# A change to a kernel

A Trainium2 kernel in raw Bass for eight cores. Each change is traced through the code before it is run; then its result is given, and at the end why.

## The inputs

From the reference program:

~~~python
kernel_name = 'mk_seq_postln_d1_jaxref_1024_f1c22a'
~~~

The reference program's inputs, by name, type and shape, before any split over the cores:

~~~text
L0_attn_src: float32 [2, 8192, 1024]
L0_attn_ln1_g: float32 [1024]
L0_attn_ln1_b: float32 [1024]
L0_attn_ln2_g: float32 [1024]
L0_attn_ln2_b: float32 [1024]
L0_attn_W1: float32 [1024, 4096]
L0_attn_b1: float32 [4096]
L0_attn_W2: float32 [4096, 1024]
L0_attn_b2: float32 [1024]
L0_ffn_Wg: float32 [8, 1024]
L0_ffn_bg: float32 [8]
L0_ffn_w1: float32 [8, 2048, 1024]
L0_ffn_w2: float32 [8, 1024, 1024]
~~~

## The kernel

This version passes the check below. Parts that the changes do not touch are left out, as marked.

~~~python
import numpy as np
import ml_dtypes
import concourse.bass as bass
import concourse.mybir as mybir
from concourse.bass_utils import run_bass_kernel_spmd
F32 = mybir.dt.float32
BF16 = mybir.dt.bfloat16
I32 = mybir.dt.int32
U32 = mybir.dt.uint32
AF = mybir.ActivationFunctionType
ALU = mybir.AluOpType
AX = mybir.AxisListType
NCORES = 8
T = 2048
HALO = 256
TH = T + 2 * HALO
D = 1024
DC = 8
H = 16
S = 8192
DFF = 4096
NHC = DFF // 128
NT = T // 128
NKT = TH // 128
NB = NT // 2
E = 8
MDFF = 2048
LN_EPS = 1e-5
CAP = 640
CT = CAP // 128
CH = CAP // 2
NSLOT = E * CAP
ROW = 1088
BIG = 4096.0
W_CT = 512
W_F = 520
W_S = 528
W_T = 536
PRE = (1, 4)
NOS = 5
SBUF_BASE = 16512
SBUF_END = 229376 - 64
class Ctr:
    def __init__(self, nc, name):
        self.h = nc.alloc_semaphore(name)
        self.n = 0
    def inc(self, instr, k=1):
        instr.then_inc(self.h, k)
        self.n += k
        return (self.h, self.n)
    def now(self):
        return (self.h, self.n)
class Bump:
    def __init__(self, lo, hi):
        self.at, self.hi = lo, hi
    def take(self, nbytes):
        o = (self.at + 31) // 32 * 32
        self.at = o + nbytes
        assert self.at <= self.hi, (self.at, self.hi)
        return o
class Builder:
    def __init__(self):
        nc = self.nc = bass.Bass("TRN2", target_bir_lowering=False)
        assert nc.sbuf_base <= SBUF_BASE, nc.sbuf_base
        self.te, self.ve, self.se, self.sy, self.ge = nc.tensor, nc.vector, nc.scalar, nc.sync, nc.gpsimd
# ... lines 66 to 75 left out
    def wait(self, eng, *toks):
        for tok in toks:
            if tok is None:
                continue
            h, n = tok
            key = (eng.engine, id(h))
            if self.seen.get(key, 0) >= n:
                continue
            self.seen[key] = n
            eng.wait_ge(h, n)
    def dram(self):
        nc = self.nc
        def ext(name, shape, dt=F32):
            return nc.dram_tensor(name, shape, dt, kind="ExternalInput").ap()
        self.d_srcP = ext("srcP", [TH, D])
        self.d_w1 = ext("w1", [D, DFF])
        self.d_w2 = ext("w2", [DFF, D])
        self.d_b1T = ext("b1T", [128, NHC])
        self.d_rows = ext("rows", [5, D])
        self.d_bg = ext("bg", [1, E])
# ... lines 96 to 103 left out
        self.d_out = nc.dram_tensor("out", [T, D], F32, kind="ExternalOutput").ap()
        self.d_y = nc.dram_tensor("y_d", [T, D], F32, kind="Internal").ap()
        self.d_acc = nc.dram_tensor("acc_d", [T, D], F32, kind="Internal").ap()
        self.d_pw1 = nc.dram_tensor("pw1_d", [len(PRE), 128, DC, MDFF], BF16, kind="Internal").ap()
        self.d_pw2 = nc.dram_tensor("pw2_d", [len(PRE), 128, DC, D], BF16, kind="Internal").ap()
        self.d_xg = nc.dram_tensor("xg_d", [NSLOT, ROW // 2], I32, kind="Internal").ap()
    def sbuf(self):
        nc = self.nc
        def at(name, shape, dt, off):
            return nc.alloc_sbuf_tensor_at(name, shape, dt, offset=off).ap()
        cb = Bump(SBUF_BASE, SBUF_BASE + 4352)
        def con(name, shape, dt):
            n = int(np.prod(shape[1:])) * (2 if dt == BF16 else 4)
            return at(name, shape, dt, cb.take(n))
        self.IDENT = con("ident_s", [128, 128], BF16)
        self.TRI = con("tri_s", [128, 2, 128], BF16)
        self.SUT = con("sut_s", [128, 128], BF16)
        self.ONESB = con("onesb_s", [128, 128], BF16)
        self.WG = con("wg_s", [128, DC, E], F32)
        self.WGC = con("wgc_s", [128, DC, 2 * E], BF16)
        self.BG = con("bg_s", [128, E], F32)
        self.B1T = con("b1t_s", [128, NHC], F32)
        self.MISC = con("misc_s", [128, 48], F32)
        self.VONES = con("vones_s", [128, NKT], BF16)
# ... lines 128 to 149 left out
        g["oh"] = con("g_oh", [128, 2, E], F32)
        g["ohm"] = con("g_ohm", [128, 2, E], F32)
        g["ind"] = con("g_ind", [128, E], BF16)
        g["df"] = con("g_df", [128, 1], F32)
        g["ex"] = con("g_ex", [128, 1], F32)
        g["w"] = con("g_w", [128, 2], F32)
        g["ow"] = con("g_ow", [128, 2, E], F32)
        g["sl"] = con("g_sl", [128, E], F32)
        g["so"] = con("g_so", [128, 2, E], F32)
        g["sf"] = con("g_sf", [128, 2], F32)
        self.SI = [con(f"si{k}_s", [128, 2], I32) for k in range(2)]
        W1O = SBUF_BASE + 4352
        W2O = W1O + 65536
        RO = W2O + 65536
        self.W1 = at("w1_s", [128, DC, DFF], BF16, W1O)
        self.W2 = at("w2_s", [128, NHC, D], BF16, W2O)
        nb = Bump(RO, SBUF_END)
        u01 = nb.take(2 * 4096)
        g1o = nb.take(4096)
        b1o = nb.take(4096)
        self.G1 = at("g1_s", [128, D], F32, g1o)
        self.B1 = at("b1_s", [128, D], F32, b1o)
        self.UBF = at("ubf", [128, D], BF16, nb.take(2048))
        RA = nb.at
        a = Bump(RA, SBUF_END)
        self.SRCB = at("srcb", [128, 7, DC, 128], BF16, a.take(7 * 2048))
        self.VTOK = at("vtok", [128, 7, 8, 130], BF16, a.take(7 * 2080))
        sfo = a.take(7 * 4096)
        self.SF = at("sf", [128, 7, D], F32, sfo)
        x = Bump(W2O + 49152, W2O + 65536)
        self.ES = at("es", [128, 4, 1280], BF16, x.take(4 * 2560))
        self.TMP = at("tmpa", [128, 2, 256], F32, x.take(2 * 1024))
        self.ONESF = at("onesf_s", [1, 128], F32, x.take(512))
        self.IDENTF = at("identf_s", [128, 128], F32, x.take(512))
        b = Bump(RA, SBUF_END)
        self.HQ = at("hq", [128, NHC, 256], BF16, b.take(16384))
        u3 = b.take(4096)
        self.B2F = at("b2f_s", [3, D], F32, u3)
        self.HII = [at(f"hi{k}", [128, ROW // 2], I32, b.take(ROW * 2)) for k in range(2)]
        self.HI = [x.bitcast(BF16) for x in self.HII]
        self.LO = at("lo", [128, D], BF16, b.take(2048))
        self.G2 = at("g2_s", [128, D], F32, b.take(4096))
        self.B2L = at("b2l_s", [128, D], F32, b.take(4096))
        self.SB = [at(f"sb{k}", [128, D], F32, b.take(4096)) for k in range(2)]
        assert u3 + 4096 + 2 * 2176 + 2048 <= sfo and b.at <= sfo + 4 * 4096
        b.at = sfo + 4 * 4096
        self.UT = at("ut", [128, DC, 256], BF16, b.take(4096))
        u2 = b.take(4096)
        self.U = [at("u0", [128, D], F32, u01), at("u1", [128, D], F32, u01 + 4096),
                  at("u2", [128, D], F32, u2), at("u3", [128, D], F32, u3)]
        hto = b.take(2048)
        self.HT = at("ht", [128, DC, 128], BF16, hto)
        self.UBF1 = at("ubf1", [128, D], BF16, hto)
        self.B2R = at("b2r_s", [3, D], BF16, b.take(2048))
        assert b.at == sfo + 7 * 4096
        self.W1E = [at(f"w1e{k}", [128, DC, MDFF], BF16, W1O + 32768 * k) for k in range(2)]
        self.W2E = [at(f"w2e{k}", [128, DC, D], BF16, W2O + 16384 * k) for k in range(2)]
        w = Bump(W2O + 32768, W2O + 65536)
        self.XT = [at(f"xt{k}", [128, DC, CAP], BF16, w.take(DC * CAP * 2)) for k in range(2)]
        self.AB = at("ab", [128, DC, CAP], BF16, w.take(DC * CAP * 2))
        c = Bump(RO, SBUF_END)
        self.XGI = [at(f"xgs{k}", [128, CT, ROW // 2], I32, c.take(CT * ROW * 2)) for k in range(2)]
        self.GA = [at(f"ga{k}", [128, D], F32, c.take(4096)) for k in range(8)]
        self.OS = [at(f"os{k}", [128, D], F32, c.take(4096)) for k in range(NOS)]
        self.SG = [at(f"sg{k}", [128, CAP], BF16, x.take(CAP * 2)) for k, x in enumerate((w, c))]
        self.XGS = [x.bitcast(BF16) for x in self.XGI]
        self.XGF = [x.bitcast(F32) for x in self.XGI]
        f = Bump(RO, SBUF_END)
        self.FX = at("fx", [128, 4, D], BF16, f.take(8192))
        self.FY = at("fy", [128, 4, D], F32, f.take(16384))
        self.FXT = at("fxt", [128, DC, 512], BF16, f.take(8192))
        self.FA = at("fa", [128, DC, 512], BF16, f.take(8192))
        self.FSG = at("fsg", [128, 512], BF16, f.take(1024))
        self.FO = at("fo", [128, D], F32, f.take(4096))
        self.PS = nc.alloc_psum_tensor("ps", [128, 8, 512], F32).ap()
        self.PSB = self.PS.bitcast(BF16)
    def sems(self):
        nc = self.nc
        self.sT, self.sV, self.sS, self.sP = (Ctr(nc, "s_" + x) for x in "tvsp")
        self.cC = Ctr(nc, "c_const")
        self.cI = Ctr(nc, "c_ident")
        self.cF = [Ctr(nc, f"c_f{k}") for k in range(3)]
        self.cB2 = Ctr(nc, "c_b2")
        self.cPW = [Ctr(nc, f"c_pw{k}") for k in range(len(PRE))]
        self.cSF = [Ctr(nc, f"c_sf{k}") for k in range(7)]
        self.cYS = [Ctr(nc, f"c_ys{k}") for k in range(3)]
        self.cW1 = Ctr(nc, "c_w1")
        self.cW2 = [Ctr(nc, f"c_w2{k}") for k in range(3)]
        self.cG1 = Ctr(nc, "c_g1")
        self.cG2 = Ctr(nc, "c_g2")
        self.cU = [Ctr(nc, f"c_u{k}") for k in range(4)]
        self.cAC = [Ctr(nc, f"c_ac{k}") for k in range(4)]
        self.cSB = [Ctr(nc, f"c_sb{k}") for k in range(2)]
        self.cXI = Ctr(nc, "c_xi")
        self.cSC = [Ctr(nc, f"c_sc{k}") for k in range(2)]
        self.cE1 = [Ctr(nc, f"c_e1{k}") for k in range(2)]
        self.cE2 = [Ctr(nc, f"c_e2{k}") for k in range(2)]
        self.cD1 = [Ctr(nc, f"c_d1{k}") for k in range(2)]
        self.cD2 = [Ctr(nc, f"c_d2{k}") for k in range(2)]
        self.cXG = [Ctr(nc, f"c_xg{k}") for k in range(2)]
        self.cGA = [Ctr(nc, f"c_ga{k}") for k in range(8)]
        self.cGS = [Ctr(nc, f"c_gs{k}") for k in range(8)]
        self.cOS = [Ctr(nc, f"c_os{k}") for k in range(NOS)]
    def preload_set(self, name):
        from concourse.hw_specs import get_activation_tables
        names = list(get_activation_tables(self.nc.m.arch).keys())
        self.se.add_instruction(mybir.InstLoadActFuncSet(
            name=self.nc.get_next_instruction_name(), act_func_set_id=names.index(name),
            ins=[], outs=[]))
    def stats(self, k, src):
        ve, sV = self.ve, self.sV
        ve.bn_stats(self.ST[k][:, 0:6], src[:, 0:512])
        self.wait(ve, sV.inc(ve.bn_stats(self.ST[k][:, 6:12], src[:, 512:1024])))
        self.wait(ve, sV.inc(ve.bn_aggr(self.MV[k], self.ST[k])))
        return sV.inc(ve.tensor_scalar_add(self.VE[k], self.MV[k][:, 1:2], LN_EPS))
    def rstd(self, k, v_ve):
        self.wait(self.ge, v_ve)
        return self.sP.inc(self.ge.tensor_tensor(self.RS[k], self.VE[k], self.MH, ALU.pow))
    def key_blocks(self, kts, hp, n, bank, col):
        mm = None
        for x, kt in enumerate(kts):
            for j in range(n):
                c = col + 128 * (n * x + j)
                mm = self.te.matmul(self.PSB[:, bank, c:c + 128], self.VTOK[:, kt % 7, hp + j, 1:129], self.IDENT,
                                    is_transpose=True, start=True, stop=True)
        return self.sT.inc(mm)
    def key_copy(self, eng, ctr, kts, hp, n, bank, col, *toks):
        self.wait(eng, *toks)
        k = len(kts)
        dst = self.SRCB[:, kts[0] % 7:kts[0] % 7 + k, hp:hp + n, :]
        src = self.PSB[:, bank, col:col + 128 * n * k].rearrange("p (k c n) -> p k c n", k=k, c=n)
        return ctr.inc(eng.tensor_copy(dst, src) if eng is self.ve else eng.copy(dst, src))
    def load_sf(self, kt, *free):
        sy = self.sy
        self.wait(sy, *free)
        self.sf_tok[kt] = self.cSF[kt % 7].inc(
            sy.dma_start(out=self.SF[:, kt % 7], in_=self.d_srcP[128 * kt:128 * kt + 128, :]), 16)
    def build_v(self, kt, *free):
        ge, sl = self.ge, kt % 7
        self.wait(ge, *free)
        self.wait(ge, self.sf_tok[kt], self.v_const)
        ge.tensor_copy(self.VTOK[:, sl, :, 0:130:129], self.VONES[:, kt:kt + 1].unsqueeze(1).broadcast_to([128, 8, 2]))
        self.vt_tok[kt] = self.sP.inc(ge.tensor_copy(
            self.VTOK[:, sl, :, 1:129], self.SF[:, kt % 7].rearrange("p (c n) -> p c n", c=8)))
    def load_w(self, i):
        if i < 8:
            r = self.d_w1.rearrange("(c p) n -> p c n", p=128)
            self.w1_tok = self.cW1.inc(self.ge.dma_start(out=self.W1[:, i, :], in_=r[:, i, :]), 16)
        else:
            j = 4 * (i - 8)
            r = self.d_w2.rearrange("(c p) n -> p c n", p=128)
            g = max(0, i - 13)
            self.w2_tok[g] = self.cW2[g].inc(self.ge.dma_start(out=self.W2[:, j:j + 4, :], in_=r[:, j:j + 4, :]), 16)
    def prologue(self):
        te, ve, se, sy, ge = self.te, self.ve, self.se, self.sy, self.ge
        self.k_tok, self.sf_tok, self.vt_tok, self.w2_tok = {}, {}, {}, {}
        rows = self.d_srcP[0:640, :].rearrange("(k p) n -> p k n", p=128)
        PARTS = ((0, 2), (2, 4), (4, 8))
        def load_part(x):
            lo, hi = (128 * h for h in PARTS[x])
            return self.cF[x].inc(sy.dma_start(out=self.SF[:, 0:5, lo:hi], in_=rows[:, :, lo:hi]), 16)
        d_f = [load_part(0)]
        v_ident = self.cI.inc(sy.dma_start(out=self.IDENT, in_=self.d_ident), 16)
        d_f.append(load_part(1))
        self.cC.inc(sy.dma_start(out=self.VONES, in_=self.d_vones), 16)
        self.v_const = self.cC.inc(sy.dma_start(out=self.TRI, in_=self.d_tri), 16)
        d_f.append(load_part(2))
        for kt in range(5):
            self.sf_tok[kt] = d_f[2]
        for kt in (5, 6):
            self.load_sf(kt)
        def cast(eng, ctr, x, k0, k1):
            h0, h1 = PARTS[x]
            self.wait(eng, d_f[x])
            return ctr.inc(eng.tensor_copy(
                self.VTOK[:, k0:k1, h0:h1, 1:129],
                self.SF[:, k0:k1, 128 * h0:128 * h1].rearrange("p k (c n) -> p k c n", n=128)))
        ve.memset(self.ONESF, 1.0)
        ve.memset(self.ONESB, 1.0)
        ve.memset(self.MH, -0.5)
        ve.memzero(self.CZ)
        ve.memset(self.CO, 1.0)
        v_a = cast(ve, self.sV, 0, 0, 3)
        p_a = cast(ge, self.sP, 0, 3, 5)
        self.wait(ve, v_ident)
        v_id = self.sV.inc(ve.tensor_copy(self.IDENTF, self.IDENT))
        self.preload_set("exp_and_others")
        p_b = cast(ge, self.sP, 1, 0, 5)
        self.wait(ge, self.v_const)
        p_one = self.sP.inc(ge.tensor_copy(self.VTOK[:, 0:5, :, 0:130:129],
                                           self.VONES[:, 0:5].unsqueeze(2).unsqueeze(3).broadcast_to([128, 5, 8, 2])))
        self.va_tok = (v_a, p_one)
        for kt in range(5):
            self.vt_tok[kt] = cast(ge, self.sP, 2, kt, kt + 1)
        for kt in (7, 8):
            self.load_sf(kt, v_a, self.vt_tok[kt - 7])
        self.build_v(5)
        self.wait(te, v_a, v_ident)
        t0 = self.key_blocks((0, 1, 2), 0, 2, 0, 0)
        self.wait(te, p_a)
        t1 = self.key_blocks((3, 4), 0, 2, 1, 0)
        k_a = (self.key_copy(se, self.sS, (0, 1, 2), 0, 2, 0, 0, t0), self.key_copy(ve, self.sV, (3, 4), 0, 2, 1, 0, t1))
        self.wait(te, *k_a)
        t = self.sT.inc(te.matmul(self.PS[:, 5, :], self.SRCB[0:64, 2, 0, :], self.SRCB[0:64, 0:4, 0, :],
                                  start=True, stop=True))
        self.wait(te, p_b)
        t0 = self.key_blocks((0, 1, 2), 2, 2, 6, 0)
# ... lines 357 to 361 left out
        def offset():
            self.wait(te, v_m, v_id)
            t = self.sT.inc(te.matmul(self.PS[0:1, 5, 0:128], self.MROW, self.IDENTF, is_transpose=True,
                                      start=True, stop=True))
            self.wait(ve, t)
            v = self.sV.inc(ve.tensor_reduce(self.MROW[0:1, :], self.PS[0:1, 5, 0:128], AX.X, ALU.max))
            self.wait(te, v)
            t = self.sT.inc(te.matmul(self.PS[:, 5, 0:1], self.ONESF, self.MROW[0:1, :], start=True, stop=True))
            self.wait(ve, t)
            return self.sV.inc(ve.tensor_scalar(self.NEGM, self.PS[:, 5, 0:1], -1.0, 24.0, ALU.mult, ALU.add))
        self.offset = offset
    def attention(self):
        te, ve, se, sy, ge = self.te, self.ve, self.se, self.sy, self.ge
        sT, sV, sS, sP = self.sT, self.sV, self.sS, self.sP
        PS, ES = self.PS, self.ES
        NU = NT * 8
        t_qk, t_pv, s_ex, v_mk, v_ev, t_kb, p_ad = {}, {}, {}, {}, {}, {}, {}
        self.wait(ve, self.v_const)
        tri = self.TRI.unsqueeze(1).broadcast_to([128, 2, 2, 128])
        def qk(n):
            i, hp = divmod(n, 8)
# ... lines 383 to 390 left out
            for j, hf in ((4, 0), (1, 1), (0, 0), (2, 1), (1, 0), (3, 1), (2, 0), (4, 1), (3, 0), (0, 1)):
# ... lines 392 to 394 left out
                mm = te.matmul(PS[:, b0 + col // 512, col % 512:col % 512 + 128],
                               self.SRCB[64 * hf:64 * hf + 64, (i + j) % 7, hp, :],
                               self.SRCB[64 * hf:64 * hf + 64, (i + 2) % 7, hp, :],
                               start=True, stop=True)
                if t_e4 is None:
                    t_e4 = sT.inc(mm)
            t_qk[n] = sT.inc(mm)
        def ex(n):
            b0 = 3 * (n % 2)
            self.wait(se, t_qk[n])
            if n >= 4:
                self.wait(se, t_pv[n - 4])
            src = bass.AP(PS.tensor, PS.offset + 512 * b0, [[4096, 128], [896, 2], [1, 640]])
            s_ex[n] = sS.inc(se.activation(ES[:, n % 4, :].rearrange("p (h k) -> p h k", h=2), src, AF.Exp,
                                           bias=self.NEGM))
        def second_half(x):
            kts = ((0, 1), (2, 3), (4,))[x]
            self.wait(te, self.vt_tok[4], *(self.k_b if x == 0 else self.k_c))
            t = self.key_blocks(kts, 4, 4, 7, 0)
            self.k_c = (self.key_copy(ve, sV, kts, 4, 4, 7, 0, t),)
        def key_part(n):
            i, hp = divmod(n, 8)
            kt = i + 5
            if hp % 2 or kt >= NKT:
                return
            h0, nk = ((0, 0), (0, 3), (3, 3), (6, 2))[hp // 2] if i == 0 else (hp, 2)
            if nk:
                self.wait(te, self.vt_tok[kt])
                t_kb[group(n)] = h0, nk, self.key_blocks((kt,), h0, nk, 6 + group(n) % 2, 520)
        def mask(n):
            self.wait(ve, s_ex[n])
            e = bass.AP(ES.tensor, ES.offset + (n % 4) * 1280, [[5120, 128], [640, 2], [512, 2], [1, 128]])
            v_mk[n] = sV.inc(ve.tensor_mul(e, e, tri))
        def group(n):
            i, hp = divmod(n, 8)
            return 4 * i + hp // 2
        def pv(n):
            i, hp = divmod(n, 8)
# ... lines 433 to 453 left out
        def load_consts():
            for out, in_ in ((self.SUT, self.d_sut), (self.B1T, self.d_b1T), (self.MISC, self.d_misc),
                             (self.WG, self.d_wgT.rearrange("(c p) e -> p c e", p=128)),
                             (self.BG, self.d_bg.broadcast_to([128, E]))):
                self.c2_tok = self.cG1.inc(sy.dma_start(out=out, in_=in_), 16)
            self.cG1.inc(sy.dma_start(out=self.G1, in_=self.d_rows[0:1, :].broadcast_to([128, D])), 16)
            self.g1_tok = self.cG1.inc(sy.dma_start(out=self.B1, in_=self.d_rows[1:2, :].broadcast_to([128, D])), 16)
        def evict(n):
            i, hp = divmod(n, 8)
            if hp % 2 == 0:
                return
            g = group(n)
            bank, k, nh = 6 + g % 2, g % 2, 4
# ... lines 467 to 539 left out
        self.p_attn = p_ad[4 * NT - 1]
    def load_u(self, t, *free):
        sy = self.sy
        self.wait(sy, self.ys_tok[t], *free)
        self.u_tok[t] = self.cU[t % 4].inc(sy.dma_start(out=self.U[t % 4], in_=self.d_y[128 * t:128 * t + 128, :]), 16)
    def load_sb(self, t, *free):
        sy = self.sy
        self.wait(sy, *free)
        self.sbl_tok[t] = self.cSB[t % 2].inc(
            sy.dma_start(out=self.SB[t % 2], in_=self.d_srcP[HALO + 128 * t:HALO + 128 * t + 128, :]), 16)
    def add_sb(self, t):
        ve = self.ve
        self.wait(ve, self.sbl_tok[t], self.g2_tok)
        self.v_sba[t] = self.sV.inc(ve.tensor_add(self.SB[t % 2], self.SB[t % 2], self.B2L))
    def prep_steps(self, t):
        ve, sV = self.ve, self.sV
        k, u = t % 2, self.U[t % 4]
        def half(x):
            self.wait(ve, self.u_tok[t])
            self.v_bs = sV.inc(ve.bn_stats(self.ST[k][:, 6 * x:6 * x + 6], u[:, 512 * x:512 * x + 512]))
        def moments():
            self.wait(ve, self.v_bs)
            self.wait(ve, sV.inc(ve.bn_aggr(self.MV[k], self.ST[k])))
            self.p_r1[t] = self.rstd(k, sV.inc(ve.tensor_scalar_add(self.VE[k], self.MV[k][:, 1:2], LN_EPS)))
        def centre():
            self.wait(ve, self.g1_tok)
            self.v_c1 = sV.inc(ve.scalar_tensor_tensor(u, u, self.MV[k][:, 0:1], self.G1, ALU.subtract, ALU.mult))
        def scale():
            self.wait(ve, self.v_c1, self.p_r1[t])
            self.v_u[t] = sV.inc(ve.scalar_tensor_tensor(u, u, self.RS[k], self.B1, ALU.mult, ALU.add))
        return [lambda: half(0), lambda: half(1), moments, centre, scale]
    def prep(self, t):
        for go in self.prep_steps(t):
            go()
    def prep_cast(self, t, eng=None, ctr=None, *free):
        eng, ctr = eng or self.se, ctr or self.sS
        self.wait(eng, self.v_u[t], self.t_ut.get(t - 1), self.vt_tok[NKT - 1], *free)
        dst, src = self.UBF1 if t == 1 else self.UBF, self.U[t % 4]
        self.s_ub[t] = ctr.inc(eng.copy(dst, src) if eng is self.se else eng.tensor_copy(dst, src))
    def transpose8(self, src, *toks, bank=3):
        te = self.te
        self.wait(te, *toks)
        if bank == 3:
            self.wait(te, self.x_bank3)
        mm = None
        for dc in range(DC):
            mm = te.matmul(self.PSB[:, bank, 128 * dc:128 * dc + 128], src[:, 128 * dc:128 * dc + 128], self.IDENT,
                           is_transpose=True, start=True, stop=True)
        return self.sT.inc(mm)
    def prep_ut(self, t, *free, bank=3):
        se = self.se
        self.t_ut[t] = self.transpose8(self.UBF1 if t == 1 else self.UBF, self.s_ub[t], bank=bank)
        self.wait(se, self.t_ut[t], *free)
        c = 128 * (t % 2)
        self.s_ut[t] = self.sS.inc(
            se.copy(self.UT[:, :, c:c + 128], self.PSB[:, bank, :].rearrange("p (c n) -> p c n", c=DC)))
        if bank == 3:
            self.x_bank3 = self.s_ut[t]
    def post(self, t):
        ve, se, sy, sV = self.ve, self.se, self.sy, self.sV
        k, u = 2 + t % 2, self.U[t % 4]
        b = 4 + 2 * (t % 2)
        self.wait(ve, self.t_f2[t], self.s_ub[t])
        self.v_f2[t] = sV.inc(ve.tensor_add(u, u, self.PS[:, b:b + 2, :].rearrange("p b n -> p (b n)")))
        self.wait(ve, self.v_f2[t])
        p = self.rstd(k, self.stats(k, u))
        self.wait(ve, sV.inc(ve.scalar_tensor_tensor(u, u, self.MV[k][:, 0:1], self.G2, ALU.subtract, ALU.mult)))
        self.wait(ve, p, self.v_sba[t])
        self.v_sb[t] = sV.inc(ve.scalar_tensor_tensor(u, u, self.RS[k], self.SB[t % 2], ALU.mult, ALU.add))
        self.wait(ve, self.v_sb[t])
        p = self.rstd(k, self.stats(k, u))
        self.wait(ve, p)
        self.v_x1[t] = sV.inc(ve.tensor_scalar(u, u, self.MV[k][:, 0:1], self.RS[k], ALU.subtract, ALU.mult))
        self.wait(sy, self.v_x1[t])
        self.ac_tok[t] = self.cAC[t % 4].inc(sy.dma_start(out=self.d_acc[128 * t:128 * t + 128, :], in_=u), 16)
        if t + 2 < NT:
            self.load_sb(t + 2, self.v_sb[t])
    def hi_cast(self, t):
        se = self.se
        self.wait(se, self.v_x1[t], self.sc_tok.get(t - 2), self.xi_tok if t % 2 else None)
        self.s_hi[t] = self.sS.inc(se.copy(self.HI[t % 2][:, 0:D], self.U[t % 4]))
    def low(self, t):
        ve = self.ve
        self.wait(ve, self.s_hi[t], self.t_lo.get(t - 1))
        self.v_lo[t] = self.sV.inc(ve.tensor_sub(self.LO, self.U[t % 4], self.HI[t % 2][:, 0:D]))
    def gate_hi(self, t):
        se = self.se
        tok = self.transpose8(self.HI[t % 2], self.s_hi[t])
        self.wait(se, tok, self.t_glo.get(t - 1))
        self.x_bank3 = self.s_ht[t] = self.sS.inc(
            se.copy(self.HT, self.PSB[:, 3, :].rearrange("p (c n) -> p c n", c=DC)))
    def gate_lo(self, t):
        te, se = self.te, self.se
        self.wait(te, self.s_ht[t], self.v_cum.get(t - 1))
        mm = None
        for dc in range(DC):
            mm = te.matmul(self.PS[:, 2, 0:16], self.HT[:, dc, :], self.WGC[:, dc, :], start=(dc == 0), stop=False)
        t_h = self.sT.inc(mm)
        self.t_lo[t] = tok = self.transpose8(self.LO, self.v_lo[t])
        self.wait(se, tok, t_h)
        self.x_bank3 = self.s_lt[t] = self.sS.inc(
            se.copy(self.HT, self.PSB[:, 3, :].rearrange("p (c n) -> p c n", c=DC)))
    def gate_mm(self, t):
        te, ve, se, sV = self.te, self.ve, self.se, self.sV
        g, PS = self.G, self.PS
        self.wait(te, self.s_lt[t])
        mm = None
        for dc in range(DC):
            mm = te.matmul(PS[:, 2, 0:8], self.HT[:, dc, :], self.WGC[:, dc, 0:8], start=False, stop=(dc == DC - 1))
        self.t_glo[t] = self.sT.inc(mm)
        w = lambda ins: self.wait(ve, sV.inc(ins))
        iota = self.MISC[:, 0:16].rearrange("p (a e) -> p a e", a=2)
        self.wait(ve, self.t_glo[t])
        w(ve.tensor_add(g["l1"], PS[:, 2, 8:16], self.BG))
        w(ve.tensor_add(g["lg"], PS[:, 2, 0:8], g["l1"]))
        w(ve.max(g["srt"], g["lg"]))
        sV.inc(ve.tensor_sub(g["df"], g["srt"][:, 1:2], g["srt"][:, 0:1]))
        v_df = sV.now()
        self.wait(se, v_df)
        s_ex = self.sS.inc(se.activation(g["ex"], g["df"], AF.Exp))
        w(ve.max_index(g["ix"], g["srt"], g["lg"]))
        w(ve.tensor_copy(g["ixf"], g["ix"][:, 0:2]))
        w(ve.tensor_tensor(g["oh"], iota, g["ixf"].unsqueeze(2).broadcast_to([128, 2, E]), ALU.is_equal))
        v_ind = sV.inc(ve.tensor_add(g["ind"], g["oh"][:, 0, :], g["oh"][:, 1, :]))
        sV.inc(ve.tensor_tensor(g["mm"][:, 0:1], g["ixf"][:, 0:1], g["ixf"][:, 1:2], ALU.min))
        w(ve.tensor_tensor(g["mm"][:, 1:2], g["ixf"][:, 0:1], g["ixf"][:, 1:2], ALU.max))
        w(ve.tensor_tensor(g["ohm"], iota, g["mm"].unsqueeze(2).broadcast_to([128, 2, E]), ALU.is_equal))
        hii = self.HII[t % 2]
        hif = hii.bitcast(F32)
        self.wait(ve, self.sc_tok.get(t - 2), self.xi_tok if t % 2 else self.v_hi0)
        sV.inc(ve.tensor_scalar(hii[:, W_F:W_F + 16].rearrange("p (a e) -> p a e", a=2), g["ohm"],
                                self.MISC[:, 32 + t:33 + t], BIG, ALU.mult, ALU.add))
        sV.inc(ve.tensor_scalar(hii[:, W_T:W_T + 1], self.MISC[:, 32 + t:33 + t], BIG, None, ALU.add))
        self.wait(ve, s_ex)
        w(ve.tensor_scalar_add(g["df"], g["ex"], 1.0))
        w(ve.reciprocal(g["w"][:, 0:1], g["df"]))
        w(ve.tensor_mul(g["w"][:, 1:2], g["ex"], g["w"][:, 0:1]))
        w(ve.tensor_mul(g["ow"], g["oh"], g["w"].unsqueeze(2).broadcast_to([128, 2, E])))
        w(ve.tensor_add(self.CTALL[:, t, :], g["ow"][:, 0, :], g["ow"][:, 1, :]))
        sV.inc(ve.tensor_copy(hif[:, W_CT:W_CT + 8], self.CTALL[:, t, :]))
        self.v_ind[t] = v_ind
    def gate_cnt(self, t):
        te, ve, ge, sV = self.te, self.ve, self.ge, self.sV
        g, PS = self.G, self.PS
        hii = self.HII[t % 2]
        w = lambda ins: self.wait(ve, sV.inc(ins))
        self.wait(te, self.v_ind[t])
        te.matmul(PS[:, 2, 16:24], self.SUT, g["ind"], start=True, stop=True)
        t_c = self.sT.inc(te.matmul(PS[:, 2, 24:32], self.ONESB, g["ind"], start=False, stop=True,
                                    skip_group_check=True))
        self.wait(ve, t_c)
        w(ve.tensor_add(g["sl"], PS[:, 2, 16:24], self.BASEC))
        self.v_cum[t] = sV.inc(ve.tensor_add(self.BASEC, PS[:, 2, 24:32], self.BASEC))
        w(ve.tensor_mul(g["so"], g["oh"], g["sl"].unsqueeze(1).broadcast_to([128, 2, E])))
        w(ve.tensor_reduce(g["sf"], g["so"], AX.X, ALU.add))
        v_si = sV.inc(ve.tensor_copy(self.SI[t % 2], g["sf"]))
        self.wait(ge, v_si, self.s_hi[t], self.xi_tok)
        for a in range(2):
            self.sc_tok[t] = self.cSC[t % 2].inc(ge.indirect_dma_start(
                out=self.d_xg, out_offset=bass.IndirectOffsetOnAxis(ap=self.SI[t % 2][:, a:a + 1], axis=0),
                in_=hii, in_offset=None, bounds_check=self.r_slot, oob_is_err=False), 16)
    def ffn(self):
        te, ve, se, sy, ge = self.te, self.ve, self.se, self.sy, self.ge
# ... lines 703 to 715 left out
        self.cB2.inc(sy.dma_start(out=self.B2F, in_=self.d_rows[4:5, :].broadcast_to([3, D])), 16)
# ... lines 717 to 743 left out
        def clear_lists():
            self.wait(se, v_in)
            self.xi_tok = self.cXI.inc(se.dma_start(
                out=self.d_xg.rearrange("(t p) c -> p t c", p=128),
                in_=self.HII[1].unsqueeze(1).broadcast_to([128, NSLOT // 128, ROW // 2])), 16)
        self.wait(te, self.w1_tok)
        precast = self.precast_list()
        s_h = {}
        for b in range(NB):
            ta, tb = 2 * b, 2 * b + 1
            pa, pb = ta - 2, tb - 2
            na, nb = ta + 2, tb + 2
            more = b + 1 < NB
            self.wait(te, self.s_ut[ta], self.s_ut[tb])
            for hc in range(NHC):
                n = b * NHC + hc
                bank = n % 2
                if n >= 2:
                    self.wait(te, s_h[n - 2])
                mm = None
                for dc in range(DC):
                    mm = te.matmul(self.PS[:, bank, 0:256], self.W1[:, dc, 128 * hc:128 * hc + 128], self.UT[:, dc, :],
                                   start=(dc == 0), stop=(dc == DC - 1))
                t1 = sT.inc(mm)
                self.wait(se, t1)
                s_h[n] = sS.inc(se.activation(self.HQ[:, hc, :], self.PS[:, bank, 0:256], AF.Relu,
                                              bias=self.B1T[:, hc:hc + 1]))
                self.t_f1end = t1
                if b == 0 and hc == 26:
                    clear_lists()
                if b > 0:
                    if hc == 0:
                        self.post(pb)
                    if hc == 1:
                        self.gate_hi(pa)
                    if hc == 4:
                        self.gate_lo(pa)
                    if hc == 10:
                        self.gate_mm(pa)
                    if hc == 12:
                        self.hi_cast(pb)
                    if hc == 14:
                        self.gate_cnt(pa)
                        self.low(pb)
                    if hc == 15:
                        self.gate_hi(pb)
                    if hc == 18:
                        self.gate_lo(pb)
                    if hc == 21:
                        self.gate_mm(pb)
                    if hc == 25:
                        self.gate_cnt(pb)
                    if hc == 28:
                        self.add_sb(ta)
                        self.add_sb(tb)
                    if hc == 26:
                        for go in precast[2 * b - 2:2 * b]:
                            go()
                    if more and hc == 2:
                        self.load_u(na, self.ac_tok[pa], self.s_hi[pa], self.v_lo[pa])
                    if more and hc == 15:
                        self.load_u(nb, self.ac_tok[pb], self.s_hi[pb], self.v_lo[pb])
                if more and hc == 22:
                    self.prep(na)
            self.wait(te, self.w2_tok[0], v_b2, self.v_attn)
            if not more:
                self.early_expert_loads()
            for k, t in enumerate((ta, tb)):
                if t >= 2:
                    self.wait(te, self.v_f2[t - 2])
                if k == 1:
                    if b == 0:
                        self.add_sb(0)
                        self.add_sb(1)
                    self.post(ta)
                for hf in range(2):
                    te.matmul(self.PS[:, 4 + 2 * k + hf, :], self.ONESB[0:3, :], self.B2R[:, 512 * hf:512 * hf + 512],
                              start=True, stop=False)
                mm = None
                for hc in range(NHC):
                    self.wait(te, s_h[b * NHC + hc], self.w2_tok[max(0, hc // 4 - 5)])
                    for hf in range(2):
                        mm = te.matmul(self.PS[:, 4 + 2 * k + hf, :], self.HQ[:, hc, 128 * k:128 * k + 128],
                                       self.W2[:, hc, 512 * hf:512 * hf + 512], start=False, stop=(hc == NHC - 1))
                    if more and k == 0:
                        if hc == 2:
                            self.prep_cast(na)
                        if hc == 8:
                            self.prep_ut(na, self.t_f1end)
                            self.prep(nb)
                        if hc == 20:
                            self.prep_cast(nb)
                        if hc == 27:
                            self.prep_ut(nb)
                    if k == 1:
                        if hc == 22:
                            self.hi_cast(ta)
                            self.low(ta)
                        if not more and hc == 25:
                            self.gate_hi(ta)
                        if not more and hc == 28:
                            self.gate_lo(ta)
                self.t_f2[t] = sT.inc(mm)
        ta, tb = NT - 2, NT - 1
        self.post(tb)
        self.gate_mm(ta)
        self.hi_cast(tb)
        self.low(tb)
        self.gate_hi(tb)
        self.gate_cnt(ta)
        self.gate_lo(tb)
        self.gate_mm(tb)
        self.gate_cnt(tb)
        self.t_f2end = self.t_f2[NT - 1]
    def early_expert_loads(self):
        self.e1_tok, self.e2_tok = {}, {}
        for go in self.load_w1e(0, self.t_f1end):
            go()
    def precast_list(self):
        ge = self.ge
        def part(x, w, lo, hi):
            def go():
                src, dst = ((self.d_mw1, self.d_pw1), (self.d_mw2, self.d_pw2))[w]
                self.pw_tok[x] = self.cPW[x].inc(ge.dma_start(
                    out=dst[x][:, lo:hi, :],
                    in_=src[PRE[x]].rearrange("(c p) n -> p c n", p=128)[:, lo:hi, :]), 16)
            return go
        self.pw_tok = {}
        out = []
        for x in range(len(PRE)):
            out += [part(x, 0, 0, 4), part(x, 0, 4, 8), part(x, 1, 0, 8)]
        return out
    def moe_entry(self):
        nc = self.nc
        te, ve, se, sy, ge = self.te, self.ve, self.se, self.sy, self.ge
        sV = self.sV
        g = self.G
        self.preload_set("silu_and_others")
        self.wait(ve, sV.now())
        self.wait(ve, sV.inc(ve.tensor_sub(g["sl"], self.BASEC, self.MISC[:, 24:32])))
        self.wait(ve, sV.inc(ve.tensor_reduce(g["df"], g["sl"], AX.X, ALU.max)))
        v_fl = sV.inc(ve.tensor_scalar(self.FLAG, g["df"], float(CAP), None, ALU.is_gt))
        for eng in (te, ve, se, sy, ge):
            self.wait(eng, v_fl)
        over = nc.values_load(self.FLAG[0:1, 0:1], min_val=0, max_val=1, skip_runtime_bounds_check_because="written as 0 or 1 by is_gt")
        with nc.If(over > 0):
            saved = dict(self.seen)
            self.dense()
            self.seen = saved
        with nc.Else():
            self.sparse()
    def load_w1e(self, e, *free):
        if e in PRE:
            self.wait(self.sy, self.pw_tok[PRE.index(e)], *free)
            self.e1_tok[e] = self.cE1[e % 2].inc(
                self.sy.dma_start(out=self.W1E[e % 2], in_=self.d_pw1[PRE.index(e)]), 16)
            return []
        def part(c):
            def go():
                self.wait(self.ge, *free)
                self.e1_tok[e] = self.cD1[e % 2].inc(self.ge.dma_start(
                    out=self.W1E[e % 2][:, c:c + 2, :],
                    in_=self.d_mw1[e].rearrange("(c p) n -> p c n", p=128)[:, c:c + 2, :]), 16)
            return go
        return [part(c) for c in (0, 2, 4, 6)]
    def load_w2e(self, e, *free):
        if e in PRE:
            self.wait(self.sy, self.pw_tok[PRE.index(e)], *free)
            self.e2_tok[e] = self.cE2[e % 2].inc(
                self.sy.dma_start(out=self.W2E[e % 2], in_=self.d_pw2[PRE.index(e)]), 16)
            return
        self.wait(self.ge, *free)
        self.e2_tok[e] = self.cD2[e % 2].inc(self.ge.dma_start(
            out=self.W2E[e % 2], in_=self.d_mw2[e].rearrange("(c p) n -> p c n", p=128)), 16)
    def sparse(self):
        te, ve, se, sy, ge = self.te, self.ve, self.se, self.sy, self.ge
        sT, sV, sS, sP = self.sT, self.sV, self.sS, self.sP
        PS, PSB = self.PS, self.PSB
        xg_tok, ga_tok, gs_tok, os_tok = {}, {}, {}, {}
        t_xt, s_xt, t_w1, t_w2, v_y, v_o = {}, {}, {}, {}, {}, {}
        end_b = (self.t_f2end, self.v_cum[NT - 1], self.s_lt[NT - 1], self.sc_tok[NT - 1], self.sc_tok[NT - 2],
                 *(self.ac_tok[t] for t in range(NT - 4, NT)))
        def load_xg(e, *free):
            self.wait(sy, *free)
            xg_tok[e] = self.cXG[e % 2].inc(sy.dma_start(
                out=self.XGI[e % 2],
                in_=self.d_xg[CAP * e:CAP * e + CAP, :].rearrange("(t p) c -> p t c", p=128)), 16)
        load_xg(0, *end_b)
        self.wait(ge, xg_tok[0], *end_b)
        self.load_w2e(0)
        self.load_w1e(1)
        self.load_w2e(1)
        load_xg(1)
        self.wait(ve, *end_b)
        v0 = None
        for k in range(8):
            v0 = sV.inc(ve.memset(self.GA[k], 0.0))
        ring_a = [[], []]
        ring_b = [[], []]
        na = nb = 0
        def transposes(e, t):
            nonlocal nb
            r = nb % 2
            nb += 1
            bank = 4 + 2 * r
            self.wait(te, xg_tok[e], *ring_b[r])
            if e == 0 and t == 0:
                self.wait(te, *end_b)
            if t == 0 and e >= 2:
                self.wait(te, t_w1[e - 2])
            mm = None
            for dc in range(DC):
                mm = te.matmul(PSB[:, bank, 128 * dc:128 * dc + 128], self.XGS[e % 2][:, t, 128 * dc:128 * dc + 128],
                               self.IDENT, is_transpose=True, start=True, stop=True)
            t_xt[e, t] = sT.inc(mm)
            xt, src = self.XT[e % 2][:, :, 128 * t:128 * t + 128], PSB[:, bank, :].rearrange("p (c n) -> p c n", c=DC)
            if e == 0 and t % 2:
                self.wait(ve, t_xt[e, t])
                s_xt[e, t] = sV.inc(ve.tensor_copy(xt, src))
            else:
                self.wait(se, t_xt[e, t])
                s_xt[e, t] = sS.inc(se.copy(xt, src))
            ring_b[r] = [s_xt[e, t]]
        self.wait(se, *end_b)
        for t in range(CT):
            transposes(0, t)
        s_sg, v_a = {}, {}
        pend = []
        for e in range(E):
            k = e % 2
            for t in range(CT):
                gi = CT * e + t
                sl = gi % 8
                self.wait(ge, v0, xg_tok[e])
                if e >= 1:
                    self.wait(ge, *(gs_tok[CT * (e - 1) + x] for x in range(CT)))
                if gi >= 8:
                    self.wait(ge, gs_tok[gi - 8], v_o.get(gi - 8))
                ga_tok[gi] = self.cGA[sl].inc(ge.indirect_dma_start(
                    out=self.GA[sl], out_offset=None, in_=self.d_acc,
                    in_offset=bass.IndirectOffsetOnAxis(ap=self.XGI[k][:, t, W_T:W_T + 1], axis=0),
                    bounds_check=self.r_tok, oob_is_err=False), 16)
            if e >= 1 and e + 1 < E and e + 1 not in PRE:
                self.load_w2e(e + 1, t_w2[e - 1, CT - 1])
            self.wait(te, self.e1_tok[e], *(s_xt[e, t] for t in range(CT)))
            for j in range(DC):
                n = DC * e + j
                ra, rb = na % 2, nb % 2
                na += 1
                nb += 1
                ba, bb = 2 * ra, 4 + 2 * rb
                mm = None
                self.wait(te, *ring_a[ra])
                for dc in range(DC):
                    for x in range(2):
                        mm = te.matmul(PS[:, ba + x, 0:CH], self.W1E[k][:, dc, 128 * j:128 * j + 128],
                                       self.XT[k][:, dc, CH * x:CH * x + CH], start=(dc == 0), stop=(dc == DC - 1))
                tg = sT.inc(mm)
                self.wait(te, *ring_b[rb])
                for dc in range(DC):
                    for x in range(2):
                        mm = te.matmul(PS[:, bb + x, 0:CH], self.W1E[k][:, dc, 1024 + 128 * j:1024 + 128 * j + 128],
                                       self.XT[k][:, dc, CH * x:CH * x + CH], start=(dc == 0), stop=(dc == DC - 1))
                tu = sT.inc(mm)
                self.wait(se, tg)
                if n >= 2:
                    self.wait(se, v_a[n - 2])
                s_sg[n] = sS.inc(se.activation(self.SG[n % 2].rearrange("p (x n) -> p x n", x=2),
                                               PS[:, ba:ba + 2, 0:CH], AF.Silu))
                ring_a[ra] = [s_sg[n]]
                self.wait(ve, s_sg[n], tu)
                if j == 0 and e >= 1:
                    self.wait(ve, t_w2[e - 1, CT - 1])
                v_a[n] = sV.inc(ve.tensor_mul(self.AB[:, j, :].rearrange("p (x n) -> p x n", x=2),
                                              self.SG[n % 2].rearrange("p (x n) -> p x n", x=2),
                                              PS[:, bb:bb + 2, 0:CH]))
                ring_b[rb] = [v_a[n]]
            t_w1[e] = sT.now()
            parts = self.load_w1e(e + 2, t_w1[e]) if e + 2 < E else []
            self.wait(te, self.e2_tok[e])
            for t in range(CT):
                gi = CT * e + t
                sl = gi % 8
                ra = na % 2
                na += 1
                ba = 2 * ra
                self.wait(te, *ring_a[ra])
                mm = None
                for f in range(DC):
                    self.wait(te, v_a[DC * e + f])
                    for hf in range(2):
                        mm = te.matmul(PS[:, ba + hf, :], self.AB[:, f, 128 * t:128 * t + 128],
                                       self.W2E[k][:, f, 512 * hf:512 * hf + 512], start=(f == 0), stop=(f == DC - 1))
                t_w2[e, t] = sT.inc(mm)
                if e + 1 < E:
                    transposes(e + 1, t)
                ga = self.GA[sl]
                self.wait(ve, t_w2[e, t], ga_tok[gi])
                v_y[gi] = sV.inc(ve.scalar_tensor_tensor(
                    ga, PS[:, ba:ba + 2, :].rearrange("p b n -> p (b n)"), self.XGF[k][:, t, W_CT + e:W_CT + e + 1], ga,
                    ALU.mult, ALU.add))
                ring_a[ra] = [v_y[gi]]
                self.wait(ve, v_y[gi])
                if e < E - 1:
                    self.wait(ge, v_y[gi])
                    gs_tok[gi] = self.cGS[sl].inc(ge.indirect_dma_start(
                        out=self.d_acc, out_offset=bass.IndirectOffsetOnAxis(ap=self.XGI[k][:, t, W_F + e:W_F + e + 1], axis=0),
                        in_=ga, in_offset=None, bounds_check=self.r_tok, oob_is_err=False), 16)
                if e > 0:
                    q = gi % 4
                    p_r = self.rstd(q, self.stats(q, ga))
                    def finish(gi=gi, sl=sl, q=q, p_r=p_r, k=k, t=t, e=e):
                        o = gi % NOS
                        self.wait(ve, p_r, os_tok.get(gi - NOS))
                        v_o[gi] = sV.inc(ve.tensor_scalar(self.OS[o], self.GA[sl], self.MV[q][:, 0:1], self.RS[q],
                                                          ALU.subtract, ALU.mult))
                        self.wait(ge, v_o[gi])
                        os_tok[gi] = self.cOS[o].inc(ge.indirect_dma_start(
                            out=self.d_out, out_offset=bass.IndirectOffsetOnAxis(ap=self.XGI[k][:, t, W_S + e:W_S + e + 1], axis=0),
                            in_=self.OS[o], in_offset=None, bounds_check=self.r_tok, oob_is_err=False), 16)
                    pend.append(finish)
                if len(pend) > 1:
                    pend.pop(0)()
                if parts:
                    parts.pop(0)()
            while pend:
                pend.pop(0)()
            if e + 2 < E:
                if e + 2 in PRE:
                    self.load_w2e(e + 2, t_w2[e, CT - 1])
                load_xg(e + 2, t_xt[e, CT - 1], v_y[CT * e + CT - 1],
                        *(gs_tok[CT * e + t] for t in range(CT)), *(os_tok.get(CT * e + t) for t in range(CT)))
        for c in self.cOS:
            self.wait(ge, c.now())
        for c in self.cGS:
            self.wait(ge, c.now())
    def dense(self):
        nc = self.nc
        te, ve, se, sy, ge = self.te, self.ve, self.se, self.sy, self.ge
        fT, fV, fS, fP = (Ctr(nc, "f_" + x) for x in "tvsp")
        fD, fO = Ctr(nc, "f_d"), Ctr(nc, "f_o")
        PS, PSB = self.PS, self.PSB
        end_b = (self.t_f1end, self.t_f2end, self.v_cum[NT - 1], self.s_lt[NT - 1],
                 *(self.sc_tok[t] for t in (NT - 2, NT - 1)),
                 *(self.ac_tok[t] for t in range(NT - 4, NT)))
        for eng in (te, ve, se, sy, ge):
            self.wait(eng, *end_b)
        self.wait(ge, *self.e1_tok.values(), *self.e2_tok.values())
        W1E, W2E = self.W1E[0], self.W2E[0]
        o_tok = t_end = v_end = None
        for c in range(4):
# ... lines 1095 to 1100 left out
            for t in range(4):
# ... lines 1102 to 1104 left out
                for dc in range(DC):
                    mm = te.matmul(PSB[:, 0, 128 * dc:128 * dc + 128], self.FX[:, t, 128 * dc:128 * dc + 128],
                                   self.IDENT, is_transpose=True, start=True, stop=True)
                self.wait(se, fT.inc(mm))
                fS.inc(se.copy(self.FXT[:, :, 128 * t:128 * t + 128],
# ... lines 1110 to 1160 left out
_NC_CACHE = {}
def get_nc():
    if "nc" not in _NC_CACHE:
        _NC_CACHE["nc"] = Builder().nc
    return _NC_CACHE["nc"]
def make_inputs(core, X):
    bf = ml_dtypes.bfloat16
# ... lines 1168 to 1178 left out
    misc[:, 0:16] = np.tile(np.arange(8), 2)[None, :]
    misc[0:3, 16:19] = np.eye(3)
    misc[:, 24:32] = (np.arange(8) * CAP)[None, :]
    misc[:, 32:48] = np.arange(16)[None, :] * 128 + np.arange(128)[:, None] - BIG
    f = lambda n: np.asarray(X[n], np.float32)
    return {
        "srcP": pad,
        "w1": np.ascontiguousarray(f("L0_attn_W1")),
        "w2": np.ascontiguousarray(f("L0_attn_W2")),
        "b1T": np.ascontiguousarray(f("L0_attn_b1").reshape(NHC, 128).T),
        "rows": np.stack([f("L0_attn_ln1_g"), f("L0_attn_ln1_b"), f("L0_attn_ln2_g"), f("L0_attn_ln2_b"),
                          f("L0_attn_b2")]),
# ... lines 1191 to 1200 left out
def kernel(**inputs):
    nc = get_nc()
    in_maps = [make_inputs(c, inputs) for c in range(NCORES)]
    res = run_bass_kernel_spmd(nc, in_maps, core_ids=list(range(NCORES)))
    out = np.empty((2, S, D), np.float32)
    for c in range(NCORES):
        b, t0 = c // 4, 2048 * (c % 4)
        out[b, t0:t0 + T] = np.asarray(res.results[c]["out"])
    return out
~~~

## The check

Each version is built for the chip and then run in the instruction-level simulator with its race detector on. The run must end, and the outputs must be finite and agree with the reference within bounds. A version can fail by a data race, a semaphore race, a deadlock, NaN or inf, wrong values, a read of memory that it has not written, or a refusal by the build. The simulator fills memory that was never written with NaN and refuses most reads of bytes that still belong to an earlier tile. The race detector takes semaphore waits and drains, with what follows from them, as order. Queue order serves between TensorE's matmuls and transposes, except in the row-tile case below; on another engine it does not order a compute instruction's write after an earlier compute instruction's read, whatever the distance. It also counts as data races, when nothing orders them, two engines on one PSUM bank and 32-partition quadrant, reads included; two matmuls from different row tiles of one tiling mode into one bank and quadrant; and two Pool instructions in which different Q7 cores both read or both write the same 16 partitions, the cores being counted from each operand's start partition. A wait on an engine's compute instruction covers its earlier compute instructions. Most reads of SBUF or PSUM bytes last written under another tensor's name are refused, padding included.

## Change 1, to the kernel above

~~~diff
--- before.py
+++ after.py
@@ -247,6 +247,7 @@
         self.cD1 = [Ctr(nc, f"c_d1{k}") for k in range(2)]
         self.cD2 = [Ctr(nc, f"c_d2{k}") for k in range(2)]
         self.cXG = [Ctr(nc, f"c_xg{k}") for k in range(2)]
+        self.cX0 = [Ctr(nc, f"c_x0{k}") for k in range(CT)]
         self.cGA = [Ctr(nc, f"c_ga{k}") for k in range(8)]
         self.cGS = [Ctr(nc, f"c_gs{k}") for k in range(8)]
         self.cOS = [Ctr(nc, f"c_os{k}") for k in range(NOS)]
@@ -845,6 +846,7 @@
                             self.gate_lo(ta)
                 self.t_f2[t] = sT.inc(mm)
         ta, tb = NT - 2, NT - 1
+        self.keep_busy(36, s_h[NB * NHC - 1])
         self.post(tb)
         self.gate_mm(ta)
         self.hi_cast(tb)
@@ -854,7 +856,12 @@
         self.gate_lo(tb)
         self.gate_mm(tb)
         self.gate_cnt(tb)
+        self.keep_busy(44)
         self.t_f2end = self.t_f2[NT - 1]
+    def keep_busy(self, n, *free):
+        self.wait(self.te, *free)
+        for _ in range(n):
+            self.te.matmul(self.PS[:, 0, :], self.IDENT, self.W2[:, 0, 0:512], start=True, stop=True)
     def early_expert_loads(self):
         self.e1_tok, self.e2_tok = {}, {}
         for go in self.load_w1e(0, self.t_f1end):
@@ -925,11 +932,16 @@
                  *(self.ac_tok[t] for t in range(NT - 4, NT)))
         def load_xg(e, *free):
             self.wait(sy, *free)
-            xg_tok[e] = self.cXG[e % 2].inc(sy.dma_start(
+            if e == 0:
+                xg_tok[e] = [self.cX0[t].inc(sy.dma_start(
+                    out=self.XGI[0][:, t, :], in_=self.d_xg[128 * t:128 * t + 128, :]), 16) for t in range(CT)]
+                return
+            xg_tok[e] = [self.cXG[e % 2].inc(sy.dma_start(
                 out=self.XGI[e % 2],
-                in_=self.d_xg[CAP * e:CAP * e + CAP, :].rearrange("(t p) c -> p t c", p=128)), 16)
+                in_=self.d_xg[CAP * e:CAP * e + CAP, :].rearrange("(t p) c -> p t c", p=128)), 16)] * CT
         load_xg(0, *end_b)
-        self.wait(ge, xg_tok[0], *end_b)
+        self.wait(ge, *xg_tok[0], *end_b)
+        self.wait(sy, *xg_tok[0])
         self.load_w2e(0)
         self.load_w1e(1)
         self.load_w2e(1)
@@ -946,7 +958,7 @@
             r = nb % 2
             nb += 1
             bank = 4 + 2 * r
-            self.wait(te, xg_tok[e], *ring_b[r])
+            self.wait(te, xg_tok[e][t], *ring_b[r])
             if e == 0 and t == 0:
                 self.wait(te, *end_b)
             if t == 0 and e >= 2:
@@ -974,7 +986,7 @@
             for t in range(CT):
                 gi = CT * e + t
                 sl = gi % 8
-                self.wait(ge, v0, xg_tok[e])
+                self.wait(ge, v0, *xg_tok[e])
                 if e >= 1:
                     self.wait(ge, *(gs_tok[CT * (e - 1) + x] for x in range(CT)))
                 if gi >= 8:
~~~

### Trace

1. The diff, hunk by hunk.
- `sems`: new `cX0`, CT = 5 counters.
- `ffn` tail: `keep_busy(36, s_h[NB * NHC - 1])` before `post(tb)`, and `keep_busy(44)` after `gate_cnt(tb)`.
- New `keep_busy`: n matmuls into `PS[:, 0, :]` (bank 0), stationary IDENT, moving `W2[:, 0, 0:512]`, with no increment.
- `load_xg`: for e = 0, five DMAs into `XGI[0][:, t, :]` on five semaphores. For other e, one DMA whose token is listed five times.
- `ge` and `sy` both wait for all of `xg_tok[0]`.
- `transposes` waits for `xg_tok[e][t]`. The gather loop waits for `*xg_tok[e]`.

2. Counters. The printed `sems` allocates about 72 handles and `dense` adds six. Five more stay below the 256 semaphores per NeuronCore that the Trainium skill (overview) gives, of which some are reserved. Each cX0[t] is incremented once, by 16, and waited at 16. Five DMAs in flight with one semaphore each cannot fill each other's count, so no semaphore race arises here.

3. Operands of `keep_busy`. IDENT is [128, 128] bf16 and the moving slice is [128, 512] bf16. The output is [128, 512] fp32, exactly 2048 bytes, one bank. Both inputs lie in SBUF and start at partition 0, and `start=True, stop=True` makes each matmul a group of its own. The instruction is legal.

4. Who wrote `W2[:, 0, 0:512]`? `load_w(8)` has j = 0 and writes chunks 0 to 3 under the name W2 with g = 0. TensorE waits for `self.w2_tok[0]` before every f2 block. ES, TMP, ONESF and IDENTF begin at W2O + 49152, while chunk 0 is W2O to W2O + 2047, so they do not cover it. `early_expert_loads` fills only W1E[0], which starts at W1O and takes 32768 bytes of W1. The first block of 36 therefore reads live W2 data.

5. Bank 0 around the first block. Does a ScalarE read still run there? Relu reads bank n % 2. The last n is 8*32 - 1 = 255 (bank 1), and n = 254 reads bank 0. The wait on s_h[255] covers the earlier ScalarE instruction s_h[254]. `post(tb)` has t = 15, so b = 6, and VectorE reads banks 6 and 7. The gate uses banks 2 and 3. Nothing else touches bank 0, so this suspicion closes.

6. Bank 0 around the second block. Between the blocks only banks 2 and 3 are written by `gate_*`. In `sparse` the transposes take banks 4 and 6. The first user of bank 0 is the gate matmul with ra = 0, on TensorE itself, and its reader waits for `tg`. The skill's TensorE page says matmuls start and complete in program order, so the dummy writes land before that group.

7. Reads of W2 by the first block against later overwrites. `load_w2e(0)` writes W2E[0], at W2O, 16384 bytes, which covers chunk 0. It follows `end_b`, which holds `v_cum[NT - 1]`. That VectorE add follows `self.wait(ve, t_c)` from `gate_cnt(15)`, and t_c is a TensorE matmul after the 36. A wait on it covers them, so the first block is ordered.

8. The same question for the second block. In TensorE order: t_c of `gate_cnt(tb)`, then 44 matmuls reading `W2[:, 0, 0:512]`, W2O bytes 0 to 1023 of each partition. None calls `sT.inc`. The following line, `self.t_f2end = self.t_f2[NT - 1]`, takes the token of the last f2 matmul, older than t_c. Every member of `end_b` is therefore a TensorE point before the 44 or another engine's work: t_f2end, v_cum[15] (after t_c), s_lt[15], sc_tok[15], sc_tok[14], ac_tok[12..15].

9. Does anything between `ffn` and the load join them? In `moe_entry`, v_fl comes from VectorE `tensor_sub`, `tensor_reduce` and `tensor_scalar` on BASEC, whose last TensorE ancestor is t_c. All five engines wait for v_fl: TensorE waits on VectorE there, but no engine waits on TensorE. `values_load` and `nc.If` show no semaphore on TensorE work. Even a sequencer-level meeting would not prove the dummy matmuls complete: the skill's PSUM page says the sequencer waits only for earlier instructions to be dispatched.

10. The GpSimd path: `load_xg(0, *end_b)` on `sy`, then `self.wait(ge, *xg_tok[0], *end_b)`, then `self.load_w2e(0)`. Expert 0 is not in PRE = (1, 4), so the DMA goes out on `ge` with empty `*free`. The five xg tokens depend on `end_b` and on data from `d_xg`, not on TensorE. Thus a DMA write to W2O..W2O + 16383 and TensorE reads of W2O..W2O + 1023 have no path between them. Before the change the last reader of W2 was f2 of tile 15, covered by t_f2end.

11. Could time hide it? 44 matmuls of N = 512 take about 9.5 µs at the isolated warm gap of the skill's TensorE page. Against that stand one slot chain, two scatters, the flag and the xg load, a few microseconds each. The margin is unclear, but a detector that takes semaphores as order needs no overlap. Should the DMA land first, the reads would also meet bytes written under W2E's name.

12. Remaining places. For e = 0 the shapes match: [128, 544] on both sides, rows 128t to 128t + 127 of slots 0 to 639, the same slots as the old rearrange. `xg_tok[e][t]` is a token for every e. VectorE's read of XGF for e = 0 comes through `ga_tok`, issued after `*xg_tok[0]` on `ge`. cXG[0] first counts at e = 2, reaching 16. `load_xg(2)` rewrites XGI[0] after t_xt[0, 4], v_y and the scatter tokens. The added `sy` wait only delays later loads. These all hold.

13. Weighing: the one fault is the unmarked second block of 44 matmuls against the W2E[0] load, in the sparse branch. It is missing on every schedule, because no token exists after those matmuls. The likely report is a data race on SBUF at W2O; a read under another name could appear only if the DMA really lands early. The residual chance rests on the unseen ordering of `nc.If`.

Verdict before the run: it fails with a data race (chance of passing: 14 in 100).

### Result

The version failed with a data race.

~~~text
RaceCondition: Single-core race (core 0)
WRITE(w2e0_132) without proper synchronization with prior op READ(w2_s_102) which is PE instruction #6579, but this WRITE is only synchronized with PE instructions through #6535. The current op is SDMA packets on SWDGE queue 0 (qPoolDynamic) engines 0,1,2,3,4,5,6,7,8,9,10,11,12,13,14,15 (#58 on engine 0).
Prior Instruction I-11001 :  PE Matmult out=[dt.float32@ps_set:[[4096, 128], [1, 512]]] in=[dt.bfloat16@w2_s_102_set:[[32768, 128], [1, 512]], dt.bfloat16@ident_s_47_set:[[128, 128], [1, 128]]] start_tensor_calc=True stop_tensor_calc=True tile_size=(128, 128) tile_position=(0, 0) 
Current Instruction I-20139 :  PL DMACopy out=[dt.bfloat16@w2e0_132_set:[[8192, 128], [1024, 8], [1, 1024]]] in=[dt.float32@mw2_set:[[1024, 128], [131072, 8], [1, 1024]]] queue=qPoolDynamic mode=Copy oob_is_err=True cce_op=AluOpType.bypass single_packet=False ant_dge_precooked=False  update:S[c_d20]+=16
~~~

## Trying a fix

Steps 8 to 10 found this fault. PE #6535 is `t_c` of `gate_cnt(tb)`, and #6579, 44 later, is the last matmul of `keep_busy(44)`. SDMA #58 is a packet of `load_w2e(0)`, writing w2e0. `t_f2end` must name that last matmul, since both branches wait for it.

~~~diff
--- before.py
+++ after.py
@@ -857,10 +857,11 @@
         self.gate_mm(tb)
         self.gate_cnt(tb)
-        self.keep_busy(44)
-        self.t_f2end = self.t_f2[NT - 1]
+        self.t_f2end = self.keep_busy(44)
     def keep_busy(self, n, *free):
         self.wait(self.te, *free)
+        mm = None
         for _ in range(n):
-            self.te.matmul(self.PS[:, 0, :], self.IDENT, self.W2[:, 0, 0:512], start=True, stop=True)
+            mm = self.te.matmul(self.PS[:, 0, :], self.IDENT, self.W2[:, 0, 0:512], start=True, stop=True)
+        return self.sT.inc(mm)
     def early_expert_loads(self):
         self.e1_tok, self.e2_tok = {}, {}
~~~

The last matmul of each block now raises `sT`, and `end_b` carries the second block's count in `sparse` and `dense`, so the W2E[0] load follows all 44 reads. The two increments come before every wait that uses later counts, and `Ctr` numbers them itself, so no deadlock arises. The split `XGI[0]` load keeps its waits. The remaining risk is a use of `t_f2end` or a bank 0 access in a left-out line. Chance of passing: 92 in 100.

The patched version passed the check.

The run confirms that the load is now ordered after the 44 reads; the patched version was not run on a chip. The patch cures the fault. It gives up the overlap of those matmuls with everything that waits for `end_b`, `load_xg(0)` and the `GA` memsets included. In `sparse`, a wait for the new token placed just before `load_w2e(0)` would hold less. The first block's increment closes nothing: its token is unused.

## Why change 1 failed

The rule is the check's: semaphore waits and drains, and what follows from them, give order, and a wait on a TensorE count covers no matmul that comes after the one that raised it. In the kernel before the change, f2 of tile 15 was W2's last reader and `t_f2end` covered it.

On a chip the sparse result would not change: bank 0 is next written with `start=(dc == 0)` before anything reads it, and the DMA's bytes are unaffected.

The trace in hindsight. Steps 8 to 10 decided it.

Step 13 is false in "no token exists after those matmuls": `t_xt[0, 0] = sT.inc(mm)` comes after them on TensorE. The load stands ahead of it in the code and waits for no such token. Step 13 also places the fault in the sparse branch alone: `dense` took the same `t_f2end` and names `W2E[0]` too, but its loads are in left-out lines, and the failing run shows only the load in `sparse`.

The recounted 72 handles, the 1024 bytes and the 9.5 µs hold. Step 11's "a few microseconds each" was a guess.

The open doubt, the ordering of `nc.If`, is settled: the failing run shows that the branch added no order. Step 13's other name, a read of bytes under W2E's name, did not come up; the patched version still reads W2 there, but the load now waits for those reads.

To carry over. When filler matmuls are added after the last token of a phase, check which buffer they read and whether the next write to those bytes, by a DMA or another engine, is ordered after a TensorE point at or after the last of them; results nobody uses still leave reads to order.
